# A change to a kernel

A Trainium2 kernel in raw Bass. Each change is traced through the code before it is run; then its result is given, and at the end why.

## The inputs

The reference program's inputs, by name, type and shape:

~~~text
x: float32 [16, 32, 128]
ctx_768: float32 [16, 512, 96]
L0_xattn_W_d2v: float32 [128, 96]
L0_xattn_b_d2v: float32 [128]
L0_xattn_W_img: float32 [128, 128]
L0_xattn_b_img: float32 [128]
L0_xattn_W_txt: float32 [128, 128]
L0_xattn_b_txt: float32 [128]
L0_xattn_W_att0: float32 [64, 128]
L0_xattn_b_att0: float32 [64]
L0_xattn_W_att1: float32 [64, 128]
L0_xattn_b_att1: float32 [64]
L0_xattn_W_f1: float32 [512, 256]
L0_xattn_b_f1: float32 [512]
L0_xattn_W_f2: float32 [128, 512]
L0_xattn_b_f2: float32 [128]
L0_attn_W_q: float32 [128, 128]
L0_attn_W_k: float32 [32, 128]
L0_attn_W_v: float32 [32, 128]
L0_attn_W_o: float32 [128, 128]
L0_ffn_gate_w1: float32 [128, 128]
L0_ffn_gate_b1: float32 [128]
L0_ffn_gate_w2: float32 [8, 128]
L0_ffn_gate_b2: float32 [8]
L0_ffn_W1: float32 [512, 128]
L0_ffn_b1: float32 [512]
L0_ffn_W2: float32 [128, 512]
L0_ffn_b2: float32 [128]
L0_ffn_TW1: float32 [8, 512, 128]
L0_ffn_Tb1: float32 [8, 512]
L0_ffn_TW2: float32 [8, 128, 512]
L0_ffn_Tb2: float32 [8, 128]
L1_xattn_Wq: float32 [128, 128]
L1_xattn_bq: float32 [128]
L1_xattn_Wk: float32 [96, 128]
L1_xattn_bk: float32 [128]
L1_xattn_Wv: float32 [96, 128]
L1_xattn_bv: float32 [128]
L1_xattn_Wo: float32 [128, 128]
L1_xattn_bo: float32 [128]
L1_attn_Wq: float32 [128, 128]
L1_attn_bq: float32 [128]
L1_attn_Wk: float32 [128, 128]
L1_attn_bk: float32 [128]
L1_attn_Wv: float32 [128, 128]
L1_attn_bv: float32 [128]
L1_attn_Wm: float32 [128, 128]
L1_attn_bm: float32 [128]
L1_ffn_w_freq_real: float32 [128, 128]
L1_ffn_w_freq_imag: float32 [128, 128]
L1_ffn_bias: float32 [128]
~~~

## The kernel

This version passes the check below. Parts that the changes do not touch are left out, as marked.

~~~python
import numpy as np
import concourse.bass as bass
from concourse import mybir
from contextlib import ExitStack
B, S, D = 16, 32, 128
P, DC = 512, 96
N = B * S
T = N // 128
CP = B * P
NCH = CP // 512
FF = 512
FC = FF // 128
E = 8
E1 = E + 1
H, HD = 16, 8
R = 4
LN_EPS = 1e-5
HEAD_SCALE = float(HD) ** -0.5
OFFSET = 1152.0
MAGIC = 1.5 * 2.0 ** 23 + 0x6400 + 128
ROUND = 1.5 * 2.0 ** 23
F16_TOP = 2048.0
MAX_FACTOR = 1024.0
MAX_FACTOR_PAIR = float(np.full(2, MAX_FACTOR, np.float16).view(np.float32)[0])
CLIP = 10000.0
X_COLS = {"d2v": (0, 128), "img": (128, 128), "txt": (256, 128), "att0": (384, 64),
          "att1": (448, 64), "f1": (512, 1024), "f2": (1536, 512)}
X_FF = 512
X_COUNT = [DC * D, D * D, D * D, D * 64, D * 64, 2 * D * FF, FF * D]
A_NAMES = ["q0", "k0", "v0", "o0", "gate1", "wo", "q1", "k1", "v1", "m1", "wr", "wi", "wk", "wv"]
A_COL = {n: 128 * i for i, n in enumerate(A_NAMES)}
A_WQR = 128 * len(A_NAMES)
A_G2 = A_WQR + 512
A_END = A_G2 + E
C_ID, C_COS, C_SIN = 0, 128, 192
C_HM, C_RM, C_MK0, C_MK1 = 256, 260, 264, 392
C_DC, C_DS, C_DCN, C_DSN, C_CNT = 520, 648, 776, 904, 1032
C_END = 1040
C_V0 = C_MK0
HPAIR = 2 * HD + 1
VC = 4 * (H // 2) * HPAIR
V_END = VC * (NCH - 1)
K_D2V, K_IMG, K_ATT, K_F1, K_G1, K_Z = 0, 1, 2, 3, 7, 8
K_BK, K_BV, K_BQR = 9, 10, 11
K_Q1, K_K1, K_V1 = 15, 16, 17
K_B1, K_TB1 = 18, 22
K_END = K_TB1 + FC * E
R_TXT, R_A0, R_A1, R_F2, R_BO, R_BM, R_FB, R_B2, R_G2 = (128 * i for i in range(9))
R_BQ = R_G2 + E
R_END = R_BQ + 128
Y_BANK = ((6, 7, 0), (1, 2, 3))
def perceiver(nc, x_in, ctx_in, wx_in, wa_in, w1_in, w2_in, const_in, cols_in, rows_in, out):
    f32, bf16, f16 = mybir.dt.float32, mybir.dt.bfloat16, mybir.dt.float16
    ALU, ACT, AX = mybir.AluOpType, mybir.ActivationFunctionType, mybir.AxisListType.X
    ctx = ExitStack()
    with ctx:
        def sb(name, shape, dt=f32):
            return ctx.enter_context(nc.sbuf_tensor(name, shape, dt))
        def sem(name):
            return ctx.enter_context(nc.semaphore(name))
# ... lines 61 to 63 left out
        w1 = sb("w1", [128, E1 * FF])
# ... lines 65 to 83 left out
        xT = sb("xT", [128, N])
        qTs = sb("qTs", [128, N])
# ... lines 86 to 105 left out
        PS = ctx.enter_context(nc.psum_tensor("PS", [128, 8, 512], f32))
# ... lines 107 to 110 left out
        vexp = sa[:, 2048:].rearrange("p (b r c) -> p b r c", b=B, r=R)
        zz = sa[:, 0:E * N].rearrange("p (e n) -> p e n", e=E)
        work = w1[:, FF:FF + 2048].rearrange("p (r n) -> p r n", r=4)
        wt = w1[:, FF + 2048:FF + 4096].rearrange("p (r n) -> p r n", r=4)
        xrep = w1[:, FF + 2048:FF + 4096]
# ... lines 116 to 126 left out
        ident = cst[:, C_ID:C_ID + 128]
        hm = cst[:, C_HM:C_HM + 4]
        rm = cst[:, C_RM:C_RM + 4]
        M_EXP0 = 19
        M_ATS, M_WB, M_SCB = 27, 28, 29
        M_V, M_G, M_SI, M_INV = 0, 20, 30, 40
        M_ABS, M_WS, M_TH, M_NTH = 50, 58, 66, 74
        M_SC = 82
        M_NMX, M_DEN, M_RD = 96, 104, 112
        M_Z4, M_RD64 = 124, 128
        M_AL, M_BE, M_ES, M_BKS, M_BQS, M_QB = 192, 193, 194, 195, 196, 200
        M_ABC = 204
        M_MX = 208
        M_HM = 224
        M_MAG, M_WA = 250, 251
        M_SAM = 256
        M_BND = 320
        M_LO, M_HI = M_BND + 6, M_BND + 7
        M_NAN = 336
        S_BANK, ST_BANK, M_BANK, O_BANK = (0, 1, 2), (3, 4), 7, (5, 6)
        def s1(i, n=1):
            return sm[:, i:i + n]
        KEYS_AFTER_ROUND = (((2, 2), (3, 3)), ((6, 2), (7, 3), (8, 4), (9, 5)))
        KEYS_IN_FF = ((10, 4), (11, 6), (12, 0), (13, 1), (14, 2), (15, 3))
        VALUES = (tuple((c, c % 4) for c in range(8)),
                  tuple((c, 4 + (c - 8) % 3) for c in range(8, 11)),
                  tuple((c, 5 + c % 2) for c in range(11, NCH)))
        LAG_T, LAG_O, ROWS_AT = 8, 13, 2
        COLLECT_LAG = 4
        VALUE_STEPS = [(b, r) for b in range(3) for r in range(1, R)][:len(VALUES[2])]
        QUANT_POOL = ((11, 12, 13, 14, 15), (11, 12, 13, 14, 15), (9, 10, 11, 12, 13, 14, 15))
        QUANT_ACT = ((1, 4, 7), (2, 6), (3, 7))
        QUANT_DVE = tuple(tuple(c for c in range(NCH) if c not in QUANT_POOL[i] + QUANT_ACT[i]) for i in range(3))
        P_BANK = (4, 6)
        PAIR_ORDER = (0, 2, 1, 3)
        MIX_BANK = (6, 7, 4, 5)
        def pt(i):
            return pt8[:, i % 12, :] if i % 12 < 8 else pt4[:, i % 12 - 8, :]
        def values_of(c, n=1):
            return cst[:, C_V0:C_V0 + VC] if c == 0 else cx[:, VC * (c - 1):VC * (c - 1 + n)]
        def pair_values(c, k, j):
            i = VC * max(c - 1, 0) + VC // 4 * k + HPAIR * j
            return cst[:, C_V0 + i:C_V0 + i + 32] if c == 0 else cx[:, i:i + 32]
        def head_queries(r, h):
            return qe[0:96, r, :, 32 * h:32 * h + 32]
        def split_queries(r):
            return qs16[0:96, r, :].rearrange("p (b q) -> p b q", q=S)
        def col(i, n=1):
            return cols[:, i:i + n]
        def row(i, n=128):
            return rows[:, i:i + n]
        def A(name, p=128):
            return wa[0:p, A_COL[name]:A_COL[name] + 128]
        def TW(name):
            c, n = X_COLS[name]
            return tern[:, c:c + n]
        names = ["ld_x", "factors", "ld_id", "ld_cnt", "ld_wf", "ld_ones", "ld_wx", "ld_wa", "ld_w1", "ld_w2", "ld_cst", "ld_cols", "ld_rows", "ld_tb2", "kst_done",
                 "out_done", "consts", "casts", "wabs", "ws_ps", "ln_stats", "ln_veps", "ln_mv", "ln_rstd", "ln_out", "gm_diag", "gm_ps",
                 "ternary", "txt_q", "txt_tp", "txt_qT", "txt_ps", "fk_tok", "fk_tp", "fkT",
                 "scale_ready", "f2_scale", "vp_ev", "ft_ok", "ctx_sums", "clip_step", "flag_ok", "nan_ok", "quant_dve", "quant_act", "quant_pool", "ctx_mm", "ctx_ev",
                 "kv_off_ps", "kv_mm", "kv_ev", "sc_ps", "sc_max", "sc_exp", "sc_tp", "sc_tev", "sc_teva", "pv_ps", "pv_read",
                 "f1_in", "f1_tp", "f1_qT", "f1_ps", "f1_ev", "f2_qd", "f2_qa", "f2_ps", "x_up", "x_tile", "x_done", "k_plain",
                 "xt_ps", "xt_ev", "xrep_ok", "qk_ps", "q_ev", "k_evd", "k_eva", "v_ps", "v_ev", "vones", "sa_ps", "sa_sub", "sa_exp",
                 "sa_tp", "sa_tevd", "sa_teva", "sa_pv", "sa_o", "ot_ps", "ot_ev", "wo_ps",
                 "g_ps", "g_relu", "g_x", "g_bc_ps", "z_ready", "u_ps", "u_pre", "u_act", "y_ps", "y_used",
                 "kp_ps", "kp_h", "kp_l", "vp_ps", "bound_in", "bound_ps", "scales_ok", "root_in", "root",
                 "lq_ps", "lq_ev", "lq_low", "lq_e", "lq_e2", "key_ones", "ls_ps", "ls_max", "ls_parts", "ls_rows_ps", "ls_rows", "lt_raw", "lt_clipped",
                 "lt_ps", "lt_exp", "lo_ps", "lo_cp", "lo_tp", "lo_norm", "lo_ev", "v_ones",
                 "ft_ps", "lin_ps", "lin_ok", "fin_ps", "dve_link", "act_link", "pool_link"]
        s = {n: sem(n) for n in names}
        ld_ws = [sem(f"ld_ws{e}") for e in range(1, E1)]
        ld_ctx = [sem(f"ld_ctx{i}") for i in range(8)]
        block = ctx.enter_context(nc.Block())
        def chunk(c):
            return slice(512 * c, 512 * c + 512)
        def tile(t):
            return slice(128 * t, 128 * t + 128)
        def unit(i):
            return slice(1024 * i, 1024 * i + 1024)
        def evacuated(layer, c):
            return c // 2 + 1 if layer == 0 else NCH // 2 + NCH * (layer - 1) + c + 1
        @block.sync
        def _(sp):
            sp.dma_start(x[:, :, :], x_in.rearrange("(t p) d -> p t d", p=128)).then_inc(s["ld_x"], 16)
            sp.dma_start(ident, const_in[:, C_ID:C_ID + 128]).then_inc(s["ld_id"], 16)
            sp.dma_start(cst[:, C_CNT:C_END], const_in[:, C_CNT:C_END]).then_inc(s["ld_cnt"], 16)
            sp.dma_start(wx[:, 0:X_FF], wx_in[:, 0:X_FF]).then_inc(s["ld_wx"], 16)
# ... lines 214 to 223 left out
            sp.dma_start(w1[:, 0:FF], w1_in[:, 0:FF]).then_inc(s["ld_w1"], 16)
            def copy_keys(half):
                c0 = CP // 2 * half
                sp.wait_ge(s["kp_h"], NCH // 2 * (half + 1))
                sp.wait_ge(s["kp_l"], NCH // 2 * (half + 1))
                for r in range(R):
                    for part in range(3):
                        sp.dma_start(kst[32 * part:32 * part + 32, r, c0:c0 + CP // 2],
                                     khl[32 * r:32 * r + 32, part % 2, c0:c0 + CP // 2]).then_inc(s["kst_done"], 16)
# ... lines 233 to 250 left out
        def _(pool):
            links = [0]
            def link(ins):
                links[0] += 1
                ins.then_inc(s["pool_link"], 1)
                pool.wait_ge(s["pool_link"], links[0])
            def rstd_of(n):
                for t in range(T):
                    pool.wait_ge(s["ln_veps"], T * n + t + 1)
                    pool.tensor_tensor(rstd[:, t:t + 1], veps[:, t:t + 1], mhalf[:, t:t + 1], ALU.pow)\
                        .then_inc(s["ln_rstd"], 1)
# ... lines 262 to 275 left out
            pool.tensor_copy(maskb[:, :, :], cst[:, C_MK0:C_MK0 + 256].rearrange("p (a b) -> p a b", a=2))\
                .then_inc(s["casts"], 1)
            def quantise(layer, src, pn):
                pool.wait_ge(s["scale_ready"], layer + 2)
                pool.wait_ge(s["quant_dve"], sum(len(QUANT_DVE[i]) for i in range(layer + 1)))
                for c in QUANT_POOL[layer]:
                    pool.tensor_scalar(yq[0:pn, chunk(c)], src[0:pn, chunk(c)], sm[0:pn, M_INV + layer:M_INV + layer + 1],
                                       MAGIC, ALU.mult, ALU.add).then_inc(s["quant_pool"], 1)
            def value_ones(k):
                for b in range(B):
                    last = pool.tensor_copy(vexp[:, b, :, 32:36], rm.unsqueeze(1).broadcast_to([128, R, 4]))
                last.then_inc(s["vones"], 1)
            def denominator_ones(part):
                c0, n = VALUES[part][0][0], len(VALUES[part])
                pool.wait_ge(s["vp_ev"], c0 + n)
                if c0 == 0:
                    pool.memset(values_of(0).rearrange("p (j n) -> p j n", n=HPAIR)[:, :, 2 * HD:HPAIR], 1.0)\
                        .then_inc(s["v_ones"], 1)
                    c0, n = 1, n - 1
                if c0 + n == NCH:
                    pool.memset(cx[:, V_END:CP], 0.0).then_inc(s["v_ones"], 1)
                pool.memset(values_of(c0, n).rearrange("p (j n) -> p j n", n=HPAIR)[:, :, 2 * HD:HPAIR], 1.0)\
                    .then_inc(s["v_ones"], 1)
            def split_maximum(b):
                k = b % 2
                mx, scaled, rest = s1(M_MX + R * k, R), mscaled[:, k, :], mrest[:, k, :]
                high, mid, low = (mparts[:, k, :, m] for m in range(3))
                pool.wait_ge(s["ls_max"], R * b + R)
                if b >= 2:
                    pool.wait_ge(s["ls_rows_ps"], b - 1)
                link(pool.tensor_scalar(scaled, mx, 1.0 / MAX_FACTOR, None, ALU.mult))
                link(pool.tensor_copy(high, scaled))
                link(pool.tensor_tensor(rest, scaled, high, ALU.subtract))
                link(pool.tensor_copy(mid, rest))
                pool.tensor_tensor(low, rest, mid, ALU.subtract).then_inc(s["ls_parts"], 1)
# ... lines 311 to 331 left out
        def _(act):
            links = [0]
            def link(ins):
                links[0] += 1
                ins.then_inc(s["act_link"], 1)
                act.wait_ge(s["act_link"], links[0])
            def affine(o, i, scale=1.0, bias=0.0, func=ACT.Identity, **kw):
                return nc.scalar.activation(o, i, func, bias=bias, scale=scale, **kw)
            act.wait_ge(s["ld_wx"], 16)
            act.wait_ge(s["consts"], 1)
            def weight_sums(n0, n1):
                for n, (c, w) in list(enumerate(X_COLS.values()))[n0:n1]:
                    last = nc.scalar.activation(big[:, int(n0 > 0), c:c + w], wx[:, c:c + w], ACT.Abs,
                                                 accum_out=s1(M_ABS + n))
                last.then_inc(s["wabs"], 1)
            weight_sums(0, 5)
            def quantise(layer, src, pn):
                act.wait_ge(s["scale_ready"], layer + 2)
                for c in QUANT_ACT[layer]:
                    affine(yq[0:pn, chunk(c)], src[0:pn, chunk(c)], scale=sm[0:pn, M_INV + layer:M_INV + layer + 1],
                           bias=sm[0:pn, M_MAG:M_MAG + 1]).then_inc(s["quant_act"], 1)
            def ctx_evacuate(layer, bias, with_sum=False, swapped=None):
                for c in range(NCH):
                    scale = s1(M_SC + layer)
                    if c >= NCH // 2 and swapped is not None:
                        scale, bias = s1(M_SCB), swapped
                    act.wait_ge(s["ctx_mm"], NCH * layer + c + 1)
                    kw = {"accum_out": avg[:, c:c + 1]} if with_sum else {}
                    affine(big[:, 0, chunk(c)], PS[:, c % 4, :], scale=scale, bias=bias, **kw)\
                        .then_inc(s["ctx_ev"], 1)
# ... lines 362 to 382 left out
            nc.scalar.copy(ft[:, 0, :], PS[:, 4, 0:128])
            affine(ft[:, 1, :], PS[:, 4, 128:256], scale=-1.0).then_inc(s["ft_ok"], 1)
            act.wait_ge(s["txt_tp"], 1)
            nc.scalar.copy(qT[:, :], PS[:, 6, 0:256].bitcast(bf16)).then_inc(s["txt_qT"], 1)
# ... lines 387 to 392 left out
            def key_high(c, bank):
                act.wait_ge(s["kp_ps"], c + 1)
                affine(khl[:, 0, chunk(c)], PS[:, bank, :], scale=s1(M_AL)).then_inc(s["kp_h"], 1)
            act.wait_ge(s["scales_ok"], 1)
            for j in range(2):
                act.wait_ge(s["fk_tp"], j + 1)
                affine(xT[:, :], PS[:, 7, :], scale=float(D) ** -0.5).then_inc(s["fkT"], 1)
                for n, t in enumerate(PAIR_ORDER):
                    act.wait_ge(s["sc_max"], T * j + n + 1)
# ... lines 402 to 413 left out
            for fc in range(FC):
                act.wait_ge(s["f1_ps"], fc + 1)
                affine(work[:, fc, :], PS[:, fc, :], scale=s1(M_SC + 5), bias=col(K_F1 + fc), func=ACT.Relu)\
                    .then_inc(s["f1_ev"], 1)
            for c, bank in KEYS_IN_FF[:2]:
                key_high(c, bank)
            act.wait_ge(s["f2_scale"], 1)
            for fc in (1, 3):
                affine(wt[:, fc, :], work[:, fc, :], scale=s1(M_INV + 6), bias=s1(M_MAG)).then_inc(s["f2_qa"], 1)
            for c, bank in KEYS_IN_FF[2:]:
                key_high(c, bank)
            def context_values(part, step=None):
                for c, bank in VALUES[part] if step is None else VALUES[part][step:step + 1]:
                    act.wait_ge(s["vp_ps"], c + 1)
                    nc.scalar.copy(values_of(c).rearrange("p (j n) -> p j n", n=HPAIR)[:, :, 0:2 * HD],
                                   PS[:, bank, :].rearrange("p (j d) -> p j d", d=2 * HD)).then_inc(s["vp_ev"], 1)
            context_values(0)
            def rows_to_features(n):
                act.wait_ge(s["xt_ps"], n)
                nc.scalar.copy(xT[:, :], PS[:, 7, :]).then_inc(s["xt_ev"], 1)
            def self_attention(k):
                act.wait_ge(s["qk_ps"], 2 * k + 1)
                affine(qTs[:, :], PS[:, 4, :], bias=col(K_Q1) if k else 0.0).then_inc(s["q_ev"], 1)
                act.wait_ge(s["k_plain"], k + 1)
                affine(kexp[:, 2, :], mix[:, :], scale=hm[:, 2:3]).then_inc(s["k_eva"], 1)
                def values(half):
                    act.wait_ge(s["v_ps"], 2 * k + half + 1)
                    b0 = 8 * (1 - half)
                    src = PS[:, 4 + b0 // 4:6 + b0 // 4, :].rearrange("p a (b r c) -> p (a b) r c", b=4, r=R)
                    for h in range(4):
                        affine(vexp[:, b0:b0 + 8, :, 8 * h:8 * h + 8], src[:, :, :, 8 * h:8 * h + 8],
                               scale=rm[:, h:h + 1]).then_inc(s["v_ev"], 1)
                values(0)
                for r in range(R):
                    act.wait_ge(s["sa_sub"], R * k + r + 1)
                    nc.scalar.activation(work[:, r, :], work[:, r, :], ACT.Exp, scale=HEAD_SCALE)\
                        .then_inc(s["sa_exp"], 1)
                for r in (1, 3):
                    act.wait_ge(s["sa_tp"], R * k + r + 1)
                    nc.scalar.copy(wt[:, r, :], PS[:, r, :]).then_inc(s["sa_teva"], 1)
                    if r == 1:
                        values(1)
                act.wait_ge(s["ot_ps"], k + 1)
                affine(xT[:, :], PS[:, 6, :], bias=col(K_V1) if k else 0.0).then_inc(s["ot_ev"], 1)
            rows_to_features(1)
            self_attention(0)
            context_values(1)
            rows_to_features(2)
            act.wait_ge(s["g_ps"], 1)
            affine(fused[:, :, :].rearrange("p t d -> p (t d)"), PS[:, 0, :], bias=col(K_G1), func=ACT.Relu)\
                .then_inc(s["g_relu"], 1)
            for fc in range(FC):
# ... lines 466 to 469 left out
            def long_queries(r):
                act.wait_ge(s["lq_ps"], r + 1)
                affine(kexp[:, r, :], PS[:, r, :], scale=s1(M_BE), bias=s1(M_BQS + r)).then_inc(s["lq_ev"], 1)
            def last_heads(r):
                act.wait_ge(s["lq_low"], r + 1)
                for h in (2, 3):
                    affine(head_queries(r, h), split_queries(r), scale=hm[0:96, h:h + 1]).then_inc(s["lq_e2"], 1)
            long_queries(0)
            long_queries(1)
# ... lines 479 to 503 left out
        def _(dve):
            V = nc.vector
            links = [0]
            def link(ins):
                links[0] += 1
                ins.then_inc(s["dve_link"], 1)
                dve.wait_ge(s["dve_link"], links[0])
            def layer_norm(n, out_tile, done=None, product=None, stats=True):
                def tile_stats(t):
                    if product is not None:
                        dve.wait_ge(s["x_tile"], n_tiles[0] + t + 1)
                    V.bn_stats(bn[:, t, :], x[:, t, :]).then_inc(s["ln_stats"], 1)
                def tile_moments(t):
                    if stats:
                        dve.wait_ge(s["ln_stats"], n_stats[0] + t + 1)
                    V.bn_aggr(mv[:, t, :], bn[:, t, :]).then_inc(s["ln_mv"], 1)
                def tile_variance(t):
                    dve.wait_ge(s["ln_mv"], T * n + t + 1)
                    V.tensor_scalar(veps[:, t:t + 1], mv[:, t, 1:2], LN_EPS, None, ALU.add).then_inc(s["ln_veps"], 1)
# ... lines 523 to 546 left out
            def maximum_of(i):
                n_gmax[0] += 1
                dve.wait_ge(s["gm_ps"], n_gmax[0])
                link(V.tensor_reduce(s1(M_G + i), PS[:, 7, 0:128], AX, ALU.max))
            def scales_of(i, ws):
                link(V.tensor_scalar(s1(M_SI + i), s1(M_G + i), 1e-8, 1.0 / 127.0, ALU.max, ALU.mult))
                V.tensor_tensor(s1(M_SC + i), s1(ws), s1(M_SI + i), ALU.mult)
                return V.reciprocal(s1(M_INV + i), s1(M_SI + i))
            def global_scale(i, ncols, ws, meanwhile=None):
                if ncols > 1:
                    link(V.tensor_reduce(s1(M_V + 18), s1(M_V, ncols), AX, ALU.max))
                v = s1(M_V + 18) if ncols > 1 else s1(M_V)
                V.tensor_scalar(diag[:, :], ident, v, None, ALU.mult).then_inc(s["gm_diag"], 1)
                if meanwhile is not None:
                    meanwhile()
                maximum_of(i)
                return scales_of(i, ws)
# ... lines 564 to 568 left out
            dve.wait_ge(s["ld_id"], 16)
            V.tensor_scalar(diag[:, :], ident, s1(M_V), None, ALU.mult).then_inc(s["gm_diag"], 1)
            def ctx_maxima(i0, i1):
                for i in range(i0, i1):
                    w = CP // 8
                    dve.wait_ge(ld_ctx[i], 16)
                    last = V.tensor_reduce(sm[0:DC, M_V + i:M_V + i + 1], cx[0:DC, i * w:(i + 1) * w], AX, ALU.max,
                                           apply_absolute_value=True)
                return last
            def ternary_of(which):
                for n, (c, w) in enumerate(X_COLS.values()):
                    if n in which:
                        last = V.tensor_scalar(tern[:, c:c + w], wx[:, c:c + w], s1(M_NTH + n), None, ALU.is_lt)
                link(last)
                for n, (c, w) in enumerate(X_COLS.values()):
                    if n in which:
                        V.scalar_tensor_tensor(tern[:, c:c + w], wx[:, c:c + w], s1(M_TH + n), tern[:, c:c + w],
                                               ALU.is_gt, ALU.subtract).then_inc(s["ternary"], 1)
# ... lines 587 to 616 left out
            def swap_heads():
                dve.wait_ge(s["ternary"], 5)
                dve.wait_ge(s["ld_cols"], 16)
                V.tensor_copy(tern[:, 512:576], tern[:, 448:512])
                V.tensor_copy(tern[:, 576:640], tern[:, 384:448])
                V.tensor_copy(sm[0:64, M_ATS:M_ATS + 1], cols[64:128, K_ATT:K_ATT + 1])
                V.tensor_copy(sm[64:128, M_ATS:M_ATS + 1], cols[0:64, K_ATT:K_ATT + 1])
# ... lines 624 to 686 left out
            def key_low(c, bank):
                dve.wait_ge(s["kp_h"], c + 1)
                V.scalar_tensor_tensor(khl[:, 1, chunk(c)], PS[:, bank, :], s1(M_AL), khl[:, 0, chunk(c)],
                                       ALU.mult, ALU.subtract).then_inc(s["kp_l"], 1)
# ... lines 691 to 736 left out
            for fc in (0, 2):
                V.tensor_scalar(wt[:, fc, :], work[:, fc, :], s1(M_INV + 6), MAGIC, ALU.mult, ALU.add)\
                    .then_inc(s["f2_qd"], 1)
            for c, bank in KEYS_IN_FF:
# ... lines 741 to 752 left out
            V.tensor_tensor(fused[:, :, 64:128], pair[:, :, :, 0], sin, ALU.mult)
            link(V.tensor_tensor(tmp[:, :, 64:128], pair[:, :, :, 1], cos, ALU.mult))
            V.tensor_tensor(fused[:, :, 0:64], fused[:, :, 0:64], tmp[:, :, 0:64], ALU.subtract)
            V.tensor_tensor(fused[:, :, 64:128], fused[:, :, 64:128], tmp[:, :, 64:128], ALU.add).then_inc(s["ln_out"], T)
            def self_attention(k):
                dve.wait_ge(s["xt_ev"], (1, 4)[k])
                V.tensor_copy(xrep.rearrange("p (b h q) -> p b h q", b=B, h=4),
                              xT[:, :].rearrange("p (b q) -> p b q", q=S).unsqueeze(2).broadcast_to([128, B, 4, S]))\
                    .then_inc(s["xrep_ok"], 1)
                dve.wait_ge(s["qk_ps"], 2 * k + 2)
                V.tensor_scalar(mix[:, :], PS[:, 5, :], col(K_K1) if k else s1(M_Z4), None, ALU.add)\
                    .then_inc(s["k_plain"], 1)
                dve.wait_ge(s["k_plain"], k + 1)
                for h in (0, 1, 3):
                    V.tensor_scalar(kexp[:, h, :], mix[:, :], hm[:, h:h + 1], None, ALU.mult).then_inc(s["k_evd"], 1)
                for r in range(R):
                    dve.wait_ge(s["sa_ps"], R * k + r + 1)
                    mx = s1(M_SAM + 16 * r, 16)
                    sc = PS[:, r, :].rearrange("p (g n) -> p g n", n=S)
                    link(V.tensor_reduce(mx, sc, AX, ALU.max))
                    V.tensor_tensor(work[:, r, :].rearrange("p (g n) -> p g n", n=S), sc,
                                    mx.unsqueeze(2).broadcast_to([128, 16, S]), ALU.subtract).then_inc(s["sa_sub"], 1)
                for r in (0, 2):
                    dve.wait_ge(s["sa_tp"], R * k + r + 1)
                    V.tensor_copy(wt[:, r, :], PS[:, r, :]).then_inc(s["sa_tevd"], 1)
                dve.wait_ge(s["sa_pv"], k + 1)
                pv = [PS[:, P_BANK[a], 0:288].rearrange("p (g c) -> p g c", c=36) for a in range(2)]
                for a in range(2):
                    last = V.reciprocal(s1(M_RD64 + 32 * a, 32).rearrange("p (g h) -> p g h", h=4), pv[a][:, :, 32:36])
                link(last)
                for a in range(2):
                    rd = s1(M_RD64 + 32 * a, 32).rearrange("p (g h) -> p g h", h=4).unsqueeze(3)\
                        .broadcast_to([128, 8, 4, HD])
                    last = V.tensor_tensor(tmp[:, 2 * a:2 * a + 2, :].rearrange("p t (r h d) -> p (t r) h d", r=R, h=4),
                                           pv[a][:, :, 0:32].rearrange("p g (h d) -> p g h d", h=4), rd, ALU.mult)
                last.then_inc(s["sa_o"], 1)
            def add_bias(r):
                link(V.tensor_tensor(x[:, :, :], x[:, :, :], row(r).unsqueeze(1).broadcast_to([128, T, D]), ALU.add))
# ... lines 791 to 800 left out
            for e in range(E):
                V.tensor_tensor(zz[:, e, :].rearrange("p (b q) -> p b q", q=S), xT[:, :].rearrange("p (b q) -> p b q", q=S),
                                gbc[:, e, :].unsqueeze(2).broadcast_to([128, B, S]), ALU.mult).then_inc(s["z_ready"], 1)
            be = "p (c b e) -> p c b e"
# ... lines 805 to 856 left out
            def clip(i):
                sc = PS[:, S_BANK[i % 3], :]
                V.tensor_copy(mix[:, :], sc).then_inc(s["clip_step"], 1)
                dve.wait_ge(s["clip_step"], 3 * i + 1)
                V.tensor_tensor(mix[:, :], mix[:, :], mix[:, :], ALU.not_equal).then_inc(s["clip_step"], 1)
                dve.wait_ge(s["clip_step"], 3 * i + 2)
                V.tensor_reduce(diag[:, 64 + i:65 + i], mix[:, :], AX, ALU.max)
                V.tensor_scalar(sc, sc, s1(M_LO), s1(M_HI), ALU.max, ALU.min).then_inc(s["clip_step"], 1)
                dve.wait_ge(s["clip_step"], 3 * i + 3)
            def clip_transposed(i):
                dve.wait_ge(s["lt_raw"], i + 1)
                sc = PS[:, ST_BANK[i % 2], :]
                V.tensor_scalar(sc, sc, s1(M_LO), s1(M_HI), ALU.max, ALU.min).then_inc(s["lt_clipped"], 1)
            def collect(t):
                dve.wait_ge(s["lo_ps"], 4 * t + 4)
                V.tensor_copy(osum[:, t % 2, :].rearrange("p (g b q) -> p b g q", g=4, b=4),
                              PS[:, O_BANK[t % 2], :].rearrange("p (b g q) -> p b g q", g=4, b=4))\
                    .then_inc(s["lo_cp"], 1)
            def by_tokens(t):
                return PS[:, O_BANK[t % 2], :].rearrange("p (a h r n) -> p a h r n", a=2, h=2, r=R)
            def reciprocals(t):
                dve.wait_ge(s["lo_tp"], 2 * t + 1)
                link(V.reciprocal(s1(M_NAN + 16 * t, 16).rearrange("p (g r) -> p g r", r=R),
                                  PS[:, O_BANK[t % 2], :].rearrange("p (g r n) -> p g r n", g=4, r=R)[:, :, :, 2 * HD]))
            def normalise(t):
                rd = s1(M_NAN + 16 * t, 16).rearrange("p (a h r) -> p a h r", a=2, h=2)
                o = tmp[:, t, :].rearrange("p (r a h d) -> p a h r d", r=R, a=2, h=2)
                for h in range(2):
                    V.tensor_tensor(o[:, :, h], by_tokens(t)[:, :, h, :, HD * h:HD * h + HD],
                                    rd[:, :, h].unsqueeze(3).broadcast_to([128, 2, R, HD]), ALU.mult)\
                        .then_inc(s["lo_norm"], 1)
            def to_features(t):
                dve.wait_ge(s["lo_tp"], 2 * t + 2)
                V.tensor_copy(qTs[:, tile(t)], PS[:, O_BANK[t % 2], 0:128]).then_inc(s["lo_ev"], 1)
            for b in range(B + 2):
                for r in range(R):
# ... lines 893 to 936 left out
        def _(pe):
            def mm(o, lhsT, rhs, start=True, stop=True, **kw):
                return nc.tensor.matmul(o, lhsT, rhs, start=start, stop=stop, **kw)
            n_gmax = [0]
            def spread_max():
                n_gmax[0] += 1
                pe.wait_ge(s["gm_diag"], n_gmax[0])
                mm(PS[:, 7, 0:128], ones[:, :], diag[:, :]).then_inc(s["gm_ps"], 1)
            def transpose_rows(bank, src, idm, f=None):
                for t in range(T):
                    o = PS[:, bank, tile(t)] if f is None else PS[:, bank, 0:256].bitcast(bf16)[:, tile(t)]
                    last = nc.tensor.transpose(o, src[:, t, :], idm)
                return last
# ... lines 950 to 953 left out
            def quantised(layer, c):
                for engine, of in (("quant_dve", QUANT_DVE), ("quant_pool", QUANT_POOL), ("quant_act", QUANT_ACT)):
                    if c in of[layer]:
                        pe.wait_ge(s[engine], sum(len(of[k]) for k in range(layer)) + of[layer].index(c) + 1)
# ... lines 958 to 961 left out
            for layer in range(3):
# ... lines 963 to 990 left out
                if layer == 2:
                    pe.wait_ge(s["ft_ok"], 1)
                    mm(PS[:, 6, 384:512], ft[:, 0, :], cosn, stop=False)
                    mm(PS[:, 6, 384:512], ft[:, 1, :], sinm, start=False).then_inc(s["lin_ps"], 1)
                pe.wait_ge(s["ternary"], 5 if layer else 1)
                for c in range(NCH):
                    quantised(layer, c)
# ... lines 998 to 1000 left out
                    elif layer:
                        pe.wait_ge(s["ctx_ev"], evacuated(layer, c - 4) if c >= 4 else evacuated(layer - 1, NCH - 1))
                    if layer == 2 and c >= NCH // 2:
                        w = tern[:, 512:640]
# ... lines 1005 to 1013 left out
            def keys(c, bank):
                mm(PS[:, bank, :], wk, cx[0:DC + 1, chunk(c)]).then_inc(s["kp_ps"], 1)
            for j in range(2):
                pe.wait_ge(s["fk_tok"], 2 * j + 2)
                transpose_rows(7, tmp, ident).then_inc(s["fk_tp"], 1)
                pe.wait_ge(s["fkT"], j + 1)
                pe.wait_ge(s["ctx_ev"], evacuated(2, NCH - 1))
# ... lines 1021 to 1030 left out
                def transposed(n):
                    t = PAIR_ORDER[n]
                    pe.wait_ge(s["sc_exp"], T * j + n + 1)
                    if n >= 2:
                        if n % 2:
                            pe.wait_ge(s["sc_teva"], 2 * j + 1)
                        else:
                            pe.wait_ge(s["sc_tev"], 2 * j + 1)
                    for k in range(4):
                        last = nc.tensor.transpose(PS[:, 4 + n % 2, tile(k)], work[:, t, tile(k)], ident)
                    last.then_inc(s["sc_tp"], 1)
# ... lines 1042 to 1075 left out
            for fc in range(FC):
                pe.wait_ge(s["kp_l"], 6 if fc < 2 else 5 + fc)
                mm(PS[:, fc, :], TW("f1")[:, 128 * fc:128 * fc + 128], qT[:, :], stop=False)
                mm(PS[:, fc, :], TW("f1")[:, FF + 128 * fc:FF + 128 * fc + 128], avg_rows, start=False)\
# ... lines 1080 to 1090 left out
            for t in range(T):
                for fc in range(FC):
                    w = TW("f2")[:, tile(fc)]
                    mm(PS[:, 5, tile(t)], wt16[:, fc, tile(t)], w, start=(fc == 0), stop=False)
                    last = mm(PS[:, 5, tile(t)], noff[:, :], w, start=False, stop=(fc == FC - 1))
            last.then_inc(s["f2_ps"], 1)
            def context_values(part, step=None):
                for n, (c, bank) in enumerate(VALUES[part] if step is None else VALUES[part][step:step + 1]):
                    n += step or 0
                    if part == 0 and c < 4:
                        pe.wait_ge(s["kp_l"], 13 + c)
                    elif n >= (4, 3, 2)[part]:
                        pe.wait_ge(s["vp_ev"], c - (3, 2, 1)[part])
                    for k in range(4):
                        a = 512 * c + 128 * k
                        last = mm(PS[:, bank, tile(k)], cx[0:DC + 1, a:a + 128], wv)
                    last.then_inc(s["vp_ps"], 1)
            context_values(0)
            def rows_to_features(n, src):
                for t in range(T):
                    pe.wait_ge(s["ln_out"], T * (n - 1) + t + 1)
                    last = nc.tensor.transpose(PS[:, 7, tile(t)], src[:, t, :], ident)
                last.then_inc(s["xt_ps"], 1)
            def self_attention(k):
                q, kk, v, o = ("q1", "k1", "v1", "m1") if k else ("q0", "k0", "v0", "o0")
                pe.wait_ge(s["xt_ev"], (1, 4)[k])
                mm(PS[:, 4, :], A(q), xT[:, :]).then_inc(s["qk_ps"], 1)
                mm(PS[:, 5, :], A(kk), xT[:, :]).then_inc(s["qk_ps"], 1)
                def values(half):
                    for b in range(8 * (1 - half), 8 * (2 - half)):
                        last = mm(PS[:, 4 + b // 4, tile(b % 4)],
                                  xrep[:, tile(b)], A(v))
                    last.then_inc(s["v_ps"], 1)
                pe.wait_ge(s["xrep_ok"], k + 1)
                values(0)
                if k == 0:
                    pe.wait_ge(s["vp_ev"], len(VALUES[0]))
                for r in range(R):
                    mm(PS[:, r, :], identb[:, :], maskb[:, k, :].unsqueeze(1).broadcast_to([128, 4, 128]), stop=False,
                       skip_group_check=True)
                pe.wait_ge(s["q_ev"], k + 1)
                pe.wait_ge(s["k_evd"], 3 * k + 3)
                pe.wait_ge(s["k_eva"], k + 1)
                for r in range(R):
                    for b in range(B):
                        t, b4 = b // 4, b % 4
                        last = mm(PS[32 * b4:32 * b4 + 32, r, tile(t)], qTs[32 * r:32 * r + 32, 32 * b:32 * b + 32],
                                  kexp[32 * r:32 * r + 32, :, 32 * b:32 * b + 32], start=False, stop=(b >= 12),
                                  skip_group_check=True)
                    last.then_inc(s["sa_ps"], 1)
                values(1)
                for r in range(R):
                    pe.wait_ge(s["sa_exp"], R * k + r + 1)
                    for t in range(T):
                        last = nc.tensor.transpose(PS[:, r, tile(t)], work[:, r, tile(t)], ident)
                    last.then_inc(s["sa_tp"], 1)
                pe.wait_ge(s["vones"], k + 1)
                for half in range(2):
                    pe.wait_ge(s["v_ev"], 8 * k + 4 * half + 4)
                    for r in range(R):
                        if r % 2:
                            pe.wait_ge(s["sa_teva"], 2 * k + r // 2 + 1)
                        else:
                            pe.wait_ge(s["sa_tevd"], 2 * k + r // 2 + 1)
                        for b in range(8 * (1 - half), 8 * (2 - half)):
                            t, b4 = b // 4, b % 4
                            c = 144 * (t % 2) + 36 * r
                            last = mm(PS[32 * b4:32 * b4 + 32, P_BANK[t // 2], c:c + 36], wt[:, r, 32 * b:32 * b + 32],
                                      vexp[:, b, r, :])
                last.then_inc(s["sa_pv"], 1)
                pe.wait_ge(s["sa_o"], k + 1)
                transpose_rows(6, tmp, ident).then_inc(s["ot_ps"], 1)
                pe.wait_ge(s["ot_ev"], k + 1)
                for t in range(T):
                    mm(PS[:, t, 0:128], xT[:, tile(t)], A(o)).then_inc(s["wo_ps"], 1)
            rows_to_features(1, fused)
            self_attention(0)
            context_values(1)
            rows_to_features(2, xn)
            pe.wait_ge(s["xt_ev"], 2)
            mm(PS[:, 0, :], A("gate1"), xT[:, :]).then_inc(s["g_ps"], 1)
            def hidden(fc, e):
                return mm(PS[:, 2 + fc, :], w1[:, FF * e + 128 * fc:FF * e + 128 * fc + 128],
                          zz[:, e - 1, :] if e else xT[:, :], start=(e == 0), stop=(e == E))
            pe.wait_ge(s["ld_w1"], 16)
            pe.wait_ge(s["vp_ev"], len(VALUES[0]) + len(VALUES[1]))
# ... lines 1177 to 1202 left out
            rows_to_features(3, xn)
            pe.wait_ge(s["xt_ev"], 3)
            for r in range(R):
                mm(PS[:, r, :], wa[:, A_WQR + 128 * r:A_WQR + 128 * r + 128], xT[:, :]).then_inc(s["lq_ps"], 1)
            def scores(i):
                b, r = i // R, i % R
                if i >= 3:
                    pe.wait_ge(s["ls_max"], i - 2)
                if b == 0:
                    pe.wait_ge(s["lq_ev"], r + 1)
                    pe.wait_ge(s["lq_e"], 2 * r + 2)
                    pe.wait_ge(s["lq_e2"], 2 * r + 2)
                mm(PS[:, S_BANK[i % 3], :], qe[0:96, r, b, :], kst[0:96, r, chunk(b)]).then_inc(s["ls_ps"], 1)
            def maxima_rows(b):
                pe.wait_ge(s["ls_parts"], b + 1)
                if b >= 1:
                    pe.wait_ge(s["ls_rows"], b)
                for r in range(R):
                    last = mm(PS[96:99, M_BANK, tile(r)], mparts[:, b % 2, r, :], identh[:, :])
                last.then_inc(s["ls_rows_ps"], 1)
# ... lines 1223 to 1227 left out
                def products(p0, p1, start):
                    for k in range(4):
                        last = mm(PS[:, ST_BANK[i % 2], tile(k)], kst[p0:p1, r, 512 * b + 128 * k:512 * b + 128 * k + 128],
                                  qe[p0:p1, r, b, :], start=start and k == 0, skip_group_check=True)
                    return last
# ... lines 1233 to 1255 left out
            def sums_to_tokens(t):
                pe.wait_ge(s["lo_cp"], t + 1)
                for g in range(4):
                    last = nc.tensor.transpose(PS[:, O_BANK[t % 2], tile(g)], osum[:, t % 2, tile(g)], ident)
                last.then_inc(s["lo_tp"], 1)
            def heads_to_features(t):
                pe.wait_ge(s["lo_norm"], 2 * t + 2)
                nc.tensor.transpose(PS[:, O_BANK[t % 2], 0:128], tmp[:, t, :], ident).then_inc(s["lo_tp"], 1)
            pe.wait_ge(s["kst_done"], 6 * R * 16)
            pe.wait_ge(s["key_ones"], 16)
# ... lines 1266 to 1286 left out
            for t in range(T):
                pe.wait_ge(s["nan_ok"], t + 1)
                mm(PS[:, t, 0:128], qTs[:, tile(t)], A("wo")).then_inc(s["wo_ps"], 1)
            rows_to_features(4, xn)
            self_attention(1)
            rows_to_features(5, xn)
            pe.wait_ge(s["xt_ev"], 5)
            for t in range(T):
                mm(PS[:, t, 0:128], xT[:, tile(t)], lin[:, :]).then_inc(s["fin_ps"], 1)
def _constants():
    c = np.zeros((128, C_END), np.float32)
# ... lines 1298 to 1313 left out
def _pad(a, rows=128):
    z = np.zeros((rows, a.shape[1]), np.float32)
    z[:a.shape[0]] = a
    return z
def kernel(**inputs):
# ... lines 1319 to 1324 left out
    def rep_heads(w):
        return np.repeat(w.reshape(R, 1, HD, D), 4, axis=1).reshape(D, D).T
# ... lines 1327 to 1329 left out
    wqr = np.tile(v[X1 + "Wq"].reshape(D, R, 1, 32), (1, 1, 4, 1)).reshape(D, 512)
# ... lines 1331 to 1336 left out
    w1 = np.concatenate([v[F0 + "W1"][None], v[F0 + "TW1"]]).transpose(2, 0, 1).reshape(D, E1 * FF)
# ... lines 1338 to 1341 left out
    cols = np.concatenate([c1(v[X + "b_d2v"]), c1(v[X + "b_img"]),
                           c1(np.concatenate([v[X + "b_att0"], v[X + "b_att1"]])), c1(v[X + "b_f1"]),
                           c1(v[F0 + "gate_b1"]), np.zeros((128, 3), np.float32),
                           c1(np.tile(v[X1 + "bq"].reshape(R, 1, 32), (1, 4, 1)).reshape(512)),
# ... lines 1346 to 1351 left out
    arrays = {
        "x_in": v["x"].reshape(N, D), "ctx_in": np.concatenate([v["ctx_768"].reshape(CP, DC).T, np.ones((1, CP), np.float32)]), "wx_in": wx, "wa_in": wa,
        "w1_in": w1, "w2_in": w2, "const_in": _constants(), "cols_in": cols, "rows_in": np.tile(row[None], (128, 1)),
# ... lines 1355 to 1357 left out
    args = [nc.dram_tensor(k, a.shape, _mybir.dt.float32, kind="ExternalInput").ap() for k, a in arrays.items()]
    args.append(nc.dram_tensor("out", (N, D), _mybir.dt.float32, kind="ExternalOutput").ap())
# ... lines 1360 to 1362 left out
~~~

## The check

Each version is built for the chip and then run in the instruction-level simulator with its race detector on. The run must end, and the outputs must be finite and agree with the reference within bounds. A version can fail by a data race, a semaphore race, a deadlock, NaN or inf, wrong values, a read of memory that it has not written, or a refusal by the build. The simulator fills memory that was never written with NaN and refuses most reads of bytes that still belong to an earlier tile.

## Change 1, to the kernel above

~~~diff
--- before.py
+++ after.py
@@ -186,7 +186,7 @@
                  "scale_ready", "f2_scale", "vp_ev", "ft_ok", "ctx_sums", "clip_step", "flag_ok", "nan_ok", "quant_dve", "quant_act", "quant_pool", "ctx_mm", "ctx_ev",
                  "kv_off_ps", "kv_mm", "kv_ev", "sc_ps", "sc_max", "sc_exp", "sc_tp", "sc_tev", "sc_teva", "pv_ps", "pv_read",
                  "f1_in", "f1_tp", "f1_qT", "f1_ps", "f1_ev", "f2_qd", "f2_qa", "f2_ps", "x_up", "x_tile", "x_done", "k_plain",
-                 "xt_ps", "xt_ev", "xrep_ok", "qk_ps", "q_ev", "k_evd", "k_eva", "v_ps", "v_ev", "vones", "sa_ps", "sa_sub", "sa_exp",
+                 "xt_ps", "xt_ev", "xrep_ok", "qk_ps", "q_ev", "k_evd", "k_eva", "v_ps", "v_ev", "v_evd", "vones", "sa_ps", "sa_sub", "sa_exp",
                  "sa_tp", "sa_tevd", "sa_teva", "sa_pv", "sa_o", "ot_ps", "ot_ev", "wo_ps",
                  "g_ps", "g_relu", "g_x", "g_bc_ps", "z_ready", "u_ps", "u_pre", "u_act", "y_ps", "y_used",
                  "kp_ps", "kp_h", "kp_l", "vp_ps", "bound_in", "bound_ps", "scales_ok", "root_in", "root",
@@ -432,27 +432,29 @@
                 act.wait_ge(s["xt_ps"], n)
                 nc.scalar.copy(xT[:, :], PS[:, 7, :]).then_inc(s["xt_ev"], 1)
             def self_attention(k):
-                act.wait_ge(s["qk_ps"], 2 * k + 1)
-                affine(qTs[:, :], PS[:, 4, :], bias=col(K_Q1) if k else 0.0).then_inc(s["q_ev"], 1)
                 act.wait_ge(s["k_plain"], k + 1)
                 affine(kexp[:, 2, :], mix[:, :], scale=hm[:, 2:3]).then_inc(s["k_eva"], 1)
-                def values(half):
-                    act.wait_ge(s["v_ps"], 2 * k + half + 1)
-                    b0 = 8 * (1 - half)
-                    src = PS[:, 4 + b0 // 4:6 + b0 // 4, :].rearrange("p a (b r c) -> p (a b) r c", b=4, r=R)
-                    for h in range(4):
-                        affine(vexp[:, b0:b0 + 8, :, 8 * h:8 * h + 8], src[:, :, :, 8 * h:8 * h + 8],
-                               scale=rm[:, h:h + 1]).then_inc(s["v_ev"], 1)
-                values(0)
-                for r in range(R):
+                act.wait_ge(s["qk_ps"], 2 * k + 2)
+                affine(qTs[:, :], PS[:, 4, :], bias=col(K_Q1) if k else 0.0).then_inc(s["q_ev"], 1)
+                def exponential(r):
                     act.wait_ge(s["sa_sub"], R * k + r + 1)
                     nc.scalar.activation(work[:, r, :], work[:, r, :], ACT.Exp, scale=HEAD_SCALE)\
                         .then_inc(s["sa_exp"], 1)
-                for r in (1, 3):
-                    act.wait_ge(s["sa_tp"], R * k + r + 1)
+                def values(h0, h1):
+                    act.wait_ge(s["v_ps"], 2 * k + 1)
+                    src = PS[:, 6:8, :].rearrange("p a (b r c) -> p (a b) r c", b=4, r=R)
+                    for h in range(h0, h1):
+                        affine(vexp[:, 8:16, :, 8 * h:8 * h + 8], src[:, :, :, 8 * h:8 * h + 8],
+                               scale=rm[:, h:h + 1]).then_inc(s["v_ev"], 1)
+                exponential(0)
+                exponential(1)
+                values(0, 2)
+                exponential(2)
+                values(2, 4)
+                exponential(3)
+                for r, transposed in ((1, 3), (3, 4)):
+                    act.wait_ge(s["sa_tp"], R * k + transposed)
                     nc.scalar.copy(wt[:, r, :], PS[:, r, :]).then_inc(s["sa_teva"], 1)
-                    if r == 1:
-                        values(1)
                 act.wait_ge(s["ot_ps"], k + 1)
                 affine(xT[:, :], PS[:, 6, :], bias=col(K_V1) if k else 0.0).then_inc(s["ot_ev"], 1)
             rows_to_features(1)
@@ -759,7 +761,7 @@
                 V.tensor_copy(xrep.rearrange("p (b h q) -> p b h q", b=B, h=4),
                               xT[:, :].rearrange("p (b q) -> p b q", q=S).unsqueeze(2).broadcast_to([128, B, 4, S]))\
                     .then_inc(s["xrep_ok"], 1)
-                dve.wait_ge(s["qk_ps"], 2 * k + 2)
+                dve.wait_ge(s["qk_ps"], 2 * k + 1)
                 V.tensor_scalar(mix[:, :], PS[:, 5, :], col(K_K1) if k else s1(M_Z4), None, ALU.add)\
                     .then_inc(s["k_plain"], 1)
                 dve.wait_ge(s["k_plain"], k + 1)
@@ -772,9 +774,14 @@
                     link(V.tensor_reduce(mx, sc, AX, ALU.max))
                     V.tensor_tensor(work[:, r, :].rearrange("p (g n) -> p g n", n=S), sc,
                                     mx.unsqueeze(2).broadcast_to([128, 16, S]), ALU.subtract).then_inc(s["sa_sub"], 1)
-                for r in (0, 2):
-                    dve.wait_ge(s["sa_tp"], R * k + r + 1)
+                for r, transposed in ((0, 2), (2, 3)):
+                    dve.wait_ge(s["sa_tp"], R * k + transposed)
                     V.tensor_copy(wt[:, r, :], PS[:, r, :]).then_inc(s["sa_tevd"], 1)
+                dve.wait_ge(s["v_ps"], 2 * k + 2)
+                src = PS[:, 4:6, :].rearrange("p a (b r c) -> p (a b) r c", b=4, r=R)
+                for h in range(4):
+                    V.tensor_scalar(vexp[:, 0:8, :, 8 * h:8 * h + 8], src[:, :, :, 8 * h:8 * h + 8], rm[:, h:h + 1], None,
+                                    ALU.mult).then_inc(s["v_evd"], 1)
                 dve.wait_ge(s["sa_pv"], k + 1)
                 pv = [PS[:, P_BANK[a], 0:288].rearrange("p (g c) -> p g c", c=36) for a in range(2)]
                 for a in range(2):
@@ -1113,21 +1120,28 @@
                 last.then_inc(s["xt_ps"], 1)
             def self_attention(k):
                 q, kk, v, o = ("q1", "k1", "v1", "m1") if k else ("q0", "k0", "v0", "o0")
-                pe.wait_ge(s["xt_ev"], (1, 4)[k])
-                mm(PS[:, 4, :], A(q), xT[:, :]).then_inc(s["qk_ps"], 1)
-                mm(PS[:, 5, :], A(kk), xT[:, :]).then_inc(s["qk_ps"], 1)
-                def values(half):
-                    for b in range(8 * (1 - half), 8 * (2 - half)):
-                        last = mm(PS[:, 4 + b // 4, tile(b % 4)],
-                                  xrep[:, tile(b)], A(v))
-                    last.then_inc(s["v_ps"], 1)
-                pe.wait_ge(s["xrep_ok"], k + 1)
-                values(0)
                 if k == 0:
                     pe.wait_ge(s["vp_ev"], len(VALUES[0]))
                 for r in range(R):
                     mm(PS[:, r, :], identb[:, :], maskb[:, k, :].unsqueeze(1).broadcast_to([128, 4, 128]), stop=False,
                        skip_group_check=True)
+                pe.wait_ge(s["xt_ev"], (1, 4)[k])
+                mm(PS[:, 5, :], A(kk), xT[:, :]).then_inc(s["qk_ps"], 1)
+                mm(PS[:, 4, :], A(q), xT[:, :]).then_inc(s["qk_ps"], 1)
+                def values(n):
+                    bank = (6, 7, 4, 5)[n]
+                    for j in range(4):
+                        b = 4 * (bank - 4) + j
+                        last = mm(PS[:, bank, tile(j)], xrep[:, tile(b)], A(v))
+                    if n % 2:
+                        last.then_inc(s["v_ps"], 1)
+                def transposed(r):
+                    pe.wait_ge(s["sa_exp"], R * k + r + 1)
+                    for t in range(T):
+                        last = nc.tensor.transpose(PS[:, r, tile(t)], work[:, r, tile(t)], ident)
+                    last.then_inc(s["sa_tp"], 1)
+                pe.wait_ge(s["xrep_ok"], k + 1)
+                values(0)
                 pe.wait_ge(s["q_ev"], k + 1)
                 pe.wait_ge(s["k_evd"], 3 * k + 3)
                 pe.wait_ge(s["k_eva"], k + 1)
@@ -1139,14 +1153,18 @@
                                   skip_group_check=True)
                     last.then_inc(s["sa_ps"], 1)
                 values(1)
-                for r in range(R):
-                    pe.wait_ge(s["sa_exp"], R * k + r + 1)
-                    for t in range(T):
-                        last = nc.tensor.transpose(PS[:, r, tile(t)], work[:, r, tile(t)], ident)
-                    last.then_inc(s["sa_tp"], 1)
+                transposed(0)
+                values(2)
+                transposed(1)
+                values(3)
+                transposed(2)
+                transposed(3)
                 pe.wait_ge(s["vones"], k + 1)
                 for half in range(2):
-                    pe.wait_ge(s["v_ev"], 8 * k + 4 * half + 4)
+                    if half:
+                        pe.wait_ge(s["v_evd"], 4 * k + 4)
+                    else:
+                        pe.wait_ge(s["v_ev"], 4 * k + 4)
                     for r in range(R):
                         if r % 2:
                             pe.wait_ge(s["sa_teva"], 2 * k + r // 2 + 1)
~~~

### Trace

1. Hunks in the diff's order.
 - Names: adds semaphore `v_evd`.
 - ACT `self_attention`: `kexp[:, 2]` before `qTs`, wait on `qk_ps` now 2k+2. `values(h0, h1)` covers only banks 6 and 7, interleaved with the exponentials. The `wt` copies of r=1,3 wait for `sa_tp` 4k+3 and 4k+4.
 - DVE: `mix` waits `qk_ps` 2k+1.
 - DVE: `wt` copies r=0,2 wait for `sa_tp` 4k+2 and 4k+3. Four new `tensor_scalar` go from banks 4 and 5 to `vexp[:, 0:8]`, incrementing `v_evd`.
 - PE: masks into banks 0-3 move ahead of the `xt_ev` wait. The k product (bank 5) precedes q (bank 4). `values(n)` does one bank of 6,7,4,5.
 - PE: transposes interleave with `values(2)` and `values(3)`. P·V waits on `v_ev` 4k+4, then `v_evd` 4k+4.

2. Semaphore supply. The names in the list come to about 140, plus 8 `ld_ws` and 8 `ld_ctx`, so about 156. The Trainium skill's overview gives 256 on the core; some of them are reserved. The one added, `v_evd`, likely fits.

3. Early masks: can they overwrite banks 0-3 while someone still reads them? For k=0 the line `pe.wait_ge(s["vp_ev"], len(VALUES[0]))` moved along with them. It waits for 8, and chunks 0..7 use banks c % 4, so ACT has read all four banks. For k=1 the banks hold the `wo` products of `mm(PS[:, t, 0:128], qTs..., A("wo"))`. The wait `xt_ev` ≥ 4 no longer stands before the masks. Still, `rows_to_features(4, xn)` comes first on PE, and waits `ln_out` 4*3+t+1, that is 13..16. The norm of tile t is of an x that includes bank t's product (`x_tile` gates `bn_stats`; parts of layer_norm are left out). All four reads are therefore done before the masks. `identb` and `maskb` are written much earlier; Pool's mask copy precedes its quantised chunks, on which PE waits in `quantised`.

4. Q and k counters. PE increments `qk_ps` to 2k+1 for bank 5 and 2k+2 for bank 4. DVE reads bank 5 at 2k+1; ACT reads bank 4 at 2k+2. Could the swap leave one reading the other's bank too soon? Both thresholds were swapped with the products, and matmuls complete in program order. DVE on bank 5 beside PE on bank 4 is two different banks. ACT now waits on `k_plain` first; DVE raises it with no need of ACT beyond `xt_ev`, which ACT has already posted. No cycle forms. The `kexp[:, 2]` write follows `k_plain`, hence the k product, which PE issues after all earlier uses of `kexp`.

5. Values into banks. n=0: bank 6, b=8..11; n=1: bank 7, b=12..15, `v_ps` 2k+1; n=2: bank 4, b=0..3; n=3: bank 5, b=4..7, `v_ps` 2k+2. The old mapping `4 + b // 4`, `tile(b % 4)` gives the same places. Bank 7 was read by ACT into `xT`, covered by `xt_ev`. Bank 4 was read for `qTs`, covered by `q_ev` before the scores. Bank 5 was read for `mix`; DVE waits for `k_plain` before the three `kexp` writes, and PE waits `k_evd` 3k+3. All closed before `values(2)`. Each product has start=True and nothing accumulates in those banks, so the bank-wide clearing of written-bits harms nothing.

6. Shared bytes. `xrep` and `wt` are both `w1[:, FF + 2048:FF + 4096]`. `wt[:, r, :]` is columns 512r..512r+511, which is `xrep` for b=4r..4r+3. Does an early `wt` copy destroy a value operand not yet read?
 - r=0 covers b=0..3, read by `values(2)`. DVE waits `sa_tp` 4k+2, posted by `transposed(1)`, issued after `values(2)`.
 - r=1 covers b=4..7, read by `values(3)`. ACT waits 4k+3, posted by `transposed(2)`, after `values(3)`.
 - r=2 covers b=8..11, read by `values(0)`; DVE waits 4k+3.
 - r=3 covers b=12..15, read by `values(1)`; ACT waits 4k+4.
 The Trainium skill's TensorE page states that matmuls start and complete in program order, so each of these increments shows the earlier reads finished. The thresholds, raised by one for r=0,1,2, serve exactly this hazard.

7. Progress of the middle part, k=0. PE: scores give `sa_ps` 1..4, `values(1)` gives `v_ps` 1, `transposed(0)` needs `sa_exp` 1, `transposed(1)` needs 2, `transposed(2)` needs 3, `transposed(3)` needs 4. ACT: exponentials 0 and 1 need only `sa_sub`; `values(0, 2)` needs `v_ps` 1, already issued before any transpose; exponential 2, `values(2, 4)`, exponential 3 follow. DVE posts all four `sa_sub` before its `sa_tp` waits. Then DVE waits `sa_tp` 2 and 3, then `v_ps` 2, posted before `transposed(2)`. No wait depends on a later one of the same ring. For k=1 every threshold shifts by its per-call count: `v_ps` 2, `v_ev` 4, `v_evd` 4, `sa_tp` 4.

8. Bank sharing there. ACT reads 6 and 7 while PE writes 0-5; DVE reads bank 0 at `sa_tp` 2 while PE may write 5 or 2; ACT reads bank 1 at `sa_tp` 3 while PE writes 3; transposes into r follow `sa_exp` r+1 and so `sa_sub`. No shared bank.

9. P·V. Half 0 (b=8..15) writes bank 6 after `v_ev` 4k+4, so all four ACT reads of 6 and 7 are done. Half 1 (b=0..7) writes bank 4 after `v_evd` 4k+4, so DVE is finished with 4 and 5. During half 0 DVE may read 4 and 5 while PE writes 6: disjoint. `context_values(1)` later writes 4, 5, 6 with no wait of its own for n<3: bank 4 is covered by `sa_o`, bank 5 by `v_evd`, bank 6 by `ot_ev`.

10. New DVE operands. `V.tensor_scalar(vexp[:, 0:8, ...], src..., rm[:, h:h + 1], None, ALU.mult)` takes one PSUM tensor and a per-partition SBUF scalar; the skill's PSUM page allows one PSUM tensor input on VectorE. Shapes are [128, 8, 4, 8] on both sides, a three-dimension free pattern since 4*128=512 merges banks. The `vexp` columns are 0..31; Pool's ones occupy 32..35. At k=1 earlier readers of that storage are PE's, ordered by `v_ps`. `value_ones`' own waits are left out, and its destination does not overlap.

11. Values are the same: scale by `rm` on DVE rather than ACT. The riskiest access is the `wt` copy over `xrep`, closed by the `sa_tp` thresholds of step 6. The next is the early mask at k=1, closed by the `ln_out` waits in `rows_to_features(4, xn)`. No fault stands on the printed lines, so a pass is expected, with a small reserve for left-out waits on the changed counters.

Verdict before the run: it passes the check (chance of passing: 90 in 100).

### Result

The version passed the check. It also gave the right result on a Trainium2 chip.

## Why change 1 passed

A near version failed with a data race:

~~~text
RaceCondition: Single-core race (core 0)
WRITE(w1) without proper synchronization with prior op READ(w1) which is PE instruction #565, but this WRITE is only synchronized with PE instructions through #564.
Prior Instruction I-3939 :  PE Matmult out=[dt.float32@PS_set+2048:[[4096, 128], [1, 128]]] in=[dt.float32@wa_set+256:[[2312, 128], [1, 128]], dt.float32@w1_set+2560:[[4608, 128], [1, 128]]] start_tensor_calc=True stop_tensor_calc=True tile_size=(128, 128) tile_position=(0, 0) 
Current Instruction I-1491 : DVE TensorCopy wait:S[sa_tp]>=1 out=[dt.float32@w1_set+2560:[[4608, 128], [1, 512]]] in=[dt.float32@PS_set:[[4096, 128], [1, 512]]]  update:S[sa_tevd]++1
~~~

From that version to this one:

~~~diff
--- before.py
+++ after.py
@@ -453,6 +453,6 @@
                 values(2, 4)
                 exponential(3)
-                for r in (1, 3):
-                    act.wait_ge(s["sa_tp"], R * k + r + 1)
+                for r, transposed in ((1, 3), (3, 4)):
+                    act.wait_ge(s["sa_tp"], R * k + transposed)
                     nc.scalar.copy(wt[:, r, :], PS[:, r, :]).then_inc(s["sa_teva"], 1)
                 act.wait_ge(s["ot_ps"], k + 1)
@@ -775,6 +775,6 @@
                     V.tensor_tensor(work[:, r, :].rearrange("p (g n) -> p g n", n=S), sc,
                                     mx.unsqueeze(2).broadcast_to([128, 16, S]), ALU.subtract).then_inc(s["sa_sub"], 1)
-                for r in (0, 2):
-                    dve.wait_ge(s["sa_tp"], R * k + r + 1)
+                for r, transposed in ((0, 2), (2, 3)):
+                    dve.wait_ge(s["sa_tp"], R * k + transposed)
                     V.tensor_copy(wt[:, r, :], PS[:, r, :]).then_inc(s["sa_tevd"], 1)
                 dve.wait_ge(s["v_ps"], 2 * k + 2)
~~~

The version holds because each copy into `wt` now comes after the last value product that reads the same bytes. The code gives `wt` and `xrep` one slice, `w1[:, FF + 2048:FF + 4096]`, so `wt[:, r, :]` lies on the `xrep` columns of b=4r to 4r+3.

The change moves `values(2)`, which reads b=0..3, behind `transposed(0)`, and `values(3)`, which reads b=4..7, behind `transposed(1)`. Hence `for r, transposed in ((0, 2), (2, 3)):` on DVE and `((1, 3), (3, 4))` on ACT: the r=0 copy waits for the transposes issued after `values(2)`, the r=1 copy for those after `values(3)`. The Trainium skill's TensorE page supplies the deciding rule: matmuls start and complete in program order.

The near version kept r + 1. Its message shows DVE I-1491 writing 512 columns from `w1_set+2560` after `S[sa_tp]>=1`, while PE matmul I-3939 reads 128 columns from `w1_set+2560` into `PS_set+2048`, which is bank 4: the first product of `values(2)`. The write is ordered only through PE instruction #564. The same overlap for r=1 on ACT follows from the code and was not run separately. In the earlier passing kernel, `values(1)` preceded every transpose, so r + 1 sufficed there.

The trace in hindsight. The forecast was right. Step 6 decided it: it found the alias of `xrep` and `wt`, matched each r with its four b, and placed both early copies after the product that reads those columns.

One phrase there is false: "raised by one for r=0,1,2". The old r + 1 gives 1, 2, 3, 4 and the new thresholds are 2, 3, 3, 4, so only r=0 and r=1 were raised; r=2 stays at 3.

Step 3 rested on left-out parts of `layer_norm` and on unprinted writes of `identb`; step 10 rested on the left-out caller of `value_ones` and on unseen uses of the `vexp` storage. The passing simulator and the right result on the chip agree with both, without showing the missing lines.

To carry over. When matrix products are moved behind instructions whose semaphore licenses an overwrite, check whether their operands share bytes with the overwritten buffer, and that each write waits for a count posted after the last such read.
